# A change to a kernel

A Trainium2 kernel in raw Bass for eight cores. Each change is traced through the code before it is run; then its result is given, and at the end why.

## The inputs

From the reference program:

~~~python
kernel_name = 'mk_prb_d1_jaxref_1024_d5003a'
def setup_inputs(seed: int = 0):
    np.random.seed(seed)
    _w = jnp.asarray
    def _L0_attn_setup():
        import jax, jax.numpy as jnp
        import numpy as np
        N_HEAD = 16
        GAMMA_MIN = 0.9
        GAMMA_MAX = 0.999
        GN_EPS = 1e-05
        def _gammas(n_head):
            lo = float(np.log(1.0 - GAMMA_MAX))
            hi = float(np.log(1.0 - GAMMA_MIN))
            return 1.0 - jnp.exp(jnp.linspace(lo, hi, n_head, dtype=jnp.float32))
        key = jax.random.key(seed)
        ks = jax.random.split(key, 5)
        B, T, C = (2, 2048, 1024)
        scale = 0.02
        return {'x': jax.random.normal(ks[0], (B, T, C), dtype=jnp.float32), 'wq': jax.random.normal(ks[1], (C, C), dtype=jnp.float32) * scale, 'wk': jax.random.normal(ks[2], (C, C), dtype=jnp.float32) * scale, 'wv': jax.random.normal(ks[3], (C, C), dtype=jnp.float32) * scale, 'wo': jax.random.normal(ks[4], (C, C), dtype=jnp.float32) * scale, 'gn_w': jnp.ones((C,), dtype=jnp.float32), 'gn_b': jnp.zeros((C,), dtype=jnp.float32)}
    _L0_attn_in = _L0_attn_setup()
    def _L0_ffn_setup():
        import jax, jax.numpy as jnp
        import numpy as np
        DIM = 1024
        HIDDEN = 3072
        SCALE = 1.0 / 127.0
        def _dequant(w_int, dtype):
            return w_int.astype(dtype) * jnp.asarray(SCALE, dtype)
        key = jax.random.key(seed)
        k_x, k_g, k_u, k_d = jax.random.split(key, 4)
        x = jax.random.normal(k_x, (4, 2048, DIM), dtype=jnp.float32)
        w_gate = jax.random.randint(k_g, (HIDDEN, DIM), -127, 128, dtype=jnp.int32)
        w_up = jax.random.randint(k_u, (HIDDEN, DIM), -127, 128, dtype=jnp.int32)
        w_down = jax.random.randint(k_d, (DIM, HIDDEN), -127, 128, dtype=jnp.int32)
        return {'x': x, 'w_gate': w_gate, 'w_up': w_up, 'w_down': w_down}
    _L0_ffn_in = _L0_ffn_setup()
    _d = {
        "L0_attn_x": _L0_attn_in["x"],
        "L0_attn_wq": _L0_attn_in["wq"],
        "L0_attn_wk": _L0_attn_in["wk"],
        "L0_attn_wv": _L0_attn_in["wv"],
        "L0_attn_wo": _L0_attn_in["wo"],
        "L0_attn_gn_w": _L0_attn_in["gn_w"],
        "L0_attn_gn_b": _L0_attn_in["gn_b"],
        "L0_ffn_w_gate": _L0_ffn_in["w_gate"],
        "L0_ffn_w_up": _L0_ffn_in["w_up"],
        "L0_ffn_w_down": _L0_ffn_in["w_down"],
    }
    _x0 = _d["L0_attn_x"]
    _d["L0_attn_x"] = jax.random.normal(jax.random.fold_in(jax.random.key(seed), 1), (32, 2048, 1024), dtype=_x0.dtype)
    del _x0
    return _d
~~~

## The kernel

This version passes the check below. Parts that the changes do not touch are left out, as marked.

~~~python
import numpy as np
import ml_dtypes
from contextlib import ExitStack
import concourse.bass as bass
import concourse.mybir as mybir
from concourse.bass_utils import run_bass_kernel_spmd
F32 = mybir.dt.float32
BF16 = mybir.dt.bfloat16
I32 = mybir.dt.int32
AF = mybir.ActivationFunctionType
ALU = mybir.AluOpType
B, T, C, H, D, FF = 32, 2048, 1024, 16, 64, 3072
NCORES = 8
BSEQ = B // NCORES
NC4 = 4
NU = 16
NP = 32
NF = BSEQ * NC4
NW = 12
R = 5
NJ = 16
L_FM = 12
NCL = 3
PAIRS = (0, 2, 4, 6, 8, 12, 14, 10)
K_ORDER = tuple(j + i for j in PAIRS for i in range(2))
SUM_ORDER = (0, 1, 2, 3, 4, 5, 6, 12, 7, 13, 8, 14, 9, 15, 10, 11)
COMBINED = ((0, 2, 4), (1, 3, 5), (6, 7))
N_AT = {q: n for n, q in enumerate((0, 2, 4, 1, 3, 5, 6, 7))}
LN_EPS = 1e-5
GN_EPS = 1e-5
INV127 = 1.0 / 127.0
CONSTS = (("ident", [128, 128], BF16), ("dq", [128, 1024], F32), ("dk", [128, 1024], F32),
          ("mask", [128, 128], F32), ("gm", [128, 1024], F32), ("g128", [128, 8], F32),
          ("bd64", [128, 128], F32), ("av32", [128, 128], F32), ("mhalf", [128, 16], F32),
          ("gnw", [128, 8], F32), ("gnb", [128, 8], F32))
def _gammas():
    lo = float(np.log(1.0 - 0.999))
    hi = float(np.log(1.0 - 0.9))
    lin = np.linspace(lo, hi, H, dtype=np.float32)
    return (1.0 - np.exp(lin.astype(np.float64)))
def make_consts():
    g = _gammas()
    i = np.arange(128, dtype=np.float64)
    dq = np.zeros((128, 8, 128), dtype=np.float32)
    dk = np.zeros((128, 8, 128), dtype=np.float32)
    gm = np.zeros((128, 8, 128), dtype=np.float32)
    g128 = np.zeros((128, 8), dtype=np.float32)
    bd = np.zeros((128, 128), dtype=np.float32)
    for half in range(2):
        rows = slice(64 * half, 64 * half + 64)
        bd[rows, rows] = 1.0 / 64.0
        for pr in range(8):
            h = 2 * pr + half
            dq[rows, pr] = (g[h] ** i).astype(np.float32)
            dk[rows, pr] = (g[h] ** (-i)).astype(np.float32)
            gm[rows, pr, rows] = np.float32(g[h] ** 128)
            g128[rows, pr] = np.float32(g[h] ** 128)
    mask = np.triu(np.ones((128, 128), dtype=np.float32))
    return dict(dq=dq.reshape(128, 1024), dk=dk.reshape(128, 1024), gm=gm.reshape(128, 1024),
                g128=g128, bd64=bd, mask=mask,
                av32=np.tile(np.eye(32, dtype=np.float32) / 8.0, (4, 4)),
                mhalf=np.full((128, 16), -0.5, dtype=np.float32),
                ident=np.eye(128, dtype=np.float32).astype(ml_dtypes.bfloat16))
# ... lines 64 to 84 left out
def d_pe0(f):
    return 15 * min(f, NCL) + 21 * max(0, f - NCL)
def d_ev0(f):
    return 8 * min(f, NCL) + 14 * max(0, f - NCL)
def build_nc():
    nc = bass.Bass("TRN2", target_bir_lowering=False)
    dram = {}
    dram["x"] = nc.dram_tensor("x", [BSEQ * NC4, 4, 128, C], F32, kind="ExternalInput").ap()
    dram["xq"] = nc.dram_tensor("xq", [BSEQ * NC4, 4, 128, C], F32, kind="ExternalInput").ap()
    dram["wa"] = nc.dram_tensor("wa", [12, 128, 2048], F32, kind="ExternalInput").ap()
    dram["wgu"] = nc.dram_tensor("wgu", [NW, 128, 4096], I32, kind="ExternalInput").ap()
    dram["wd"] = nc.dram_tensor("wd", [6, 128, 4096], I32, kind="ExternalInput").ap()
    dram["wo"] = nc.dram_tensor("wo", [2, 128, 4096], F32, kind="ExternalInput").ap()
    for nm, shp, dt in CONSTS:
        dram[nm] = nc.dram_tensor(nm, shp, dt, kind="ExternalInput").ap()
    dram["out"] = nc.dram_tensor("out", [BSEQ * NC4, 4, 128, C], F32, kind="ExternalOutput").ap()
    for nm, n in (("s_a", 6), ("s_gu", NW), ("s_d", 8), ("s_n", 14)):
        dram[nm] = nc.dram_tensor(nm, [n, 128, 4096], BF16, kind="Internal").ap()
    with ExitStack() as ctx:
        def S(name, shape, dt):
            return ctx.enter_context(nc.sbuf_tensor("sb_" + name, shape, dt))
        xn = S("xn", [128, 4 * 4096], BF16)
        yt = S("yt", [128, 4 * 4096], BF16)
        ha = S("ha", [128, 24 * 512], BF16)
        ring = [S(f"ring{i}", [128, 4096], BF16) for i in range(R)]
        sums = S("sums", [128, 3 * 4096], BF16)
        xt = [S(f"xt{i}", [128, 1024], F32) for i in range(4)]
        xtm = [S(f"xtm{i}", [128, 1024], BF16) for i in range(2)]
        cst = {nm: S(nm, shp, dt) for nm, shp, dt in CONSTS}
        ul = S("ul", [128, 1024], F32)
        ut = [S(f"ut{i}", [128, 384], F32) for i in range(2)]
        rt = [S(f"rt{i}", [128, 384], BF16) for i in range(2)]
        rl = [S(f"rl{i}", [128, 1024], BF16) for i in range(2)]
        silu = [S(f"silu{i}", [128, 512], F32) for i in range(2)]
        st6 = S("st6", [128, 96], F32)
        lnw = S("lnw", [128, 32], F32)
        lnr = S("lnr", [128, 32], F32)
        lnq = S("lnq", [128, 16], F32)
        lnp = S("lnp", [128, 48], F32)
        gst = S("gst", [128, 192], F32)
        gmv = S("gmv", [128, 16], F32)
        gr = S("gr", [128, 16], F32)
        gs = S("gs", [128, 32], F32)
        ab = S("ab", [128, 24], F32)
        vt2 = S("vt2", [128, 1024], BF16)
        ident = cst["ident"]
        qh = [ha[:, 4096 + 512 * i:4096 + 512 * (i + 1)] for i in range(4)]
        kh = [ha[:, 6144 + 512 * i:6144 + 512 * (i + 1)] for i in range(2)]
        vt = [ha[:, 7168:8192], ha[:, 8192:9216], vt2[:]]
        ktm = [ha[:, 9216 + 512 * i:9216 + 512 * (i + 1)] for i in range(2)]
        at = [ha[:, 10240 + 1024 * i:10240 + 1024 * (i + 1)] for i in range(2)]
        pb = [ctx.enter_context(nc.psum_tensor(f"pb{i}", [128, 512], F32)) for i in range(8)]
        def sem(name):
            return ctx.enter_context(nc.semaphore(name))
        c_in = {nm: sem("c_" + nm) for nm, _, _ in CONSTS}
        c_rest = {nm: sem("c_rest_" + nm) for nm in ("dq", "dk", "gm")}
# ... lines 141 to 150 left out
        v_pe, q_pe, k_pe, t_pe, s_pe, kv_pe, y_pe, l_pe = (
            sem(n) for n in ("v_pe", "q_pe", "k_pe", "t_pe", "s_pe", "kv_pe", "y_pe", "l_pe"))
        g_pe, u_pe, d_pe, gm_pe = (sem(n) for n in ("g_pe", "u_pe", "d_pe", "gm_pe"))
        v_ev, t_ev, y_ev, g_ev, cast_a, na_ev = (
            sem(n) for n in ("v_ev", "t_ev", "y_ev", "g_ev", "cast_a", "na_ev"))
        q_ev, k_ev, s_ev, st_ev, bn_ev, h_ev, d_ev, ln_v, gn_v, z_ev, x_ev, s52_ev, s1_ev = (
            sem(n) for n in ("q_ev", "k_ev", "s_ev", "st_ev", "bn_ev", "h_ev", "d_ev", "ln_v", "gn_v", "z_ev",
                             "x_ev", "s52_ev", "s1_ev"))
        nv_ev = sem("nv_ev")
        r_ev, aff, ln_p, gn_p, yap, cast_p = (sem(n) for n in ("r_ev", "aff", "ln_p", "gn_p", "yap", "cast_p"))
# ... lines 161 to 173 left out
        def piece(j):
            b = piece_at[j]
            t = yt[:, 4096 * b:4096 * (b + 1)] if b < 4 else xn[:, 4096 * (b - 2):4096 * (b - 1)]
            return t.bitcast(F32)
        def piece_to(j):
            hf, part, kind = j // 6, j // 3 % 2, j % 3
            t = ring[kind][:] if hf == 0 else sums[:, 4096 * kind:4096 * (kind + 1)]
            return t.rearrange("p (k n) -> p k n", k=8)[:, :, 256 * part:256 * part + 256]
        def proj_w(kind, s, hf):
            i = ("v", "q", "k").index(kind)
            return ring[slot_of[(kind, s, 0)]][:] if hf == 0 else sums[:, 4096 * i:4096 * (i + 1)]
        def proj_in(kind, s, hf):
            return landed[(kind, s, 0)] if hf == 0 else (s_in[("v", "q", "k").index(kind)], 16 * s)
        def d_block(f, q, a, c):
            slot = ring[slot_of[("d", f, q)]]
            return slot[:].rearrange("p (j a c n) -> p j a c n", j=2, a=2, c=2)[:, :, a, c, :]
# ... lines 190 to 197 left out
        def wait_n_out(e, n):
            if n > 1:
                e.wait_ge(n_st[n % 2], 16 * (1 + n % 2) * (n // 2))
            else:
                e.wait_ge(a_st, 96)
                e.wait_ge(v_pe, 2 * NU)
                e.wait_ge(k_pe, NP)
                if n == 1:
                    e.wait_ge(r_ev, 2 * NP)
        def a_tile(f, m):
            if m < 24:
                return ha[:, 512 * m:512 * (m + 1)]
            o = 4096 * (f % NC4) + 512 * (m - 24)
            return yt[:, o:o + 512]
        def xn_at(c, kc):
            return xn[:, 4096 * c + 512 * kc:4096 * c + 512 * (kc + 1)]
        def quad(t, g):
            return t[:].rearrange("p (k g f) -> p k g f", k=8, g=4)[:, :, g, :]
        def a_ln_chunk(s, c):
            if s == 0:
                return c + 1 if c < 3 else None
            return 4 * s + 3 if c == 1 else None
        def f_ln_chunk(f):
            s, i = divmod(f, NC4)
            return 4 * (s + 1) + i - 1 if i > 0 and s + 1 < BSEQ else None
        def sync_program(e):
            def load_x(key, mt):
                kind, n = key
                i = xjob[key]
                if i > 0:
                    before, m = jobs[i - 1]
                    if before == "ln":
                        e.wait_ge(aff, 4 * m + mt + 1)
                    else:
                        e.wait_ge(out_st[mt], 16 * (m + 1))
                e.dma_start(out=xt[mt][:], in_=dram["xq" if kind == "ln" else "x"][n, mt]).then_inc(x_in[mt], 16)
            def const(nm):
                e.dma_start(out=cst[nm][:], in_=dram[nm]).then_inc(c_in[nm], 16)
            def const_first(nm):
                e.dma_start(out=cst[nm][:, 0:256], in_=dram[nm][:, 0:256]).then_inc(c_in[nm], 16)
            def const_rest(nm):
                e.dma_start(out=cst[nm][:, 256:1024], in_=dram[nm][:, 256:1024]).then_inc(c_rest[nm], 16)
            def raw(j):
                if j >= 6:
                    before = max(i for i in range(j) if piece_at[i] == piece_at[j])
                    e.wait_ge(*cast_of[before])
                e.dma_start(out=piece(j), in_=dram["wa"][j]).then_inc(raw_in[j], 16)
            def wait_released(key):
                kind, a, b = key
# ... lines 247 to 285 left out
            def sums_load(s, kind):
                e.wait_ge(d_pe, d_pe0(4 * s - 1) + (3, 12, 15)[kind])
                e.dma_start(out=sums[:, 4096 * kind:4096 * (kind + 1)],
                            in_=dram["s_a"][3 + kind]).then_inc(s_in[kind], 16)
# ... lines 290 to 302 left out
            raw(2)
            const_first("dk")
            const("mask")
            const("g128")
            const_first("gm")
            raw(3)
            load_x(("ln", 1), 0)
# ... lines 310 to 355 left out
        def gpsimd_program(e):
            def cast(j):
                e.wait_ge(raw_in[j], 16)
                e.tensor_copy(piece_to(j), piece(j).rearrange("p (k n) -> p k n", k=8)).then_inc(cast_p, 1)
            def stage(i):
                if i < NW:
                    dst, src, done = dram["s_gu"][i], dram["wgu"][i], staged_gu[i]
                else:
                    q = i - NW
                    src = dram["wo"][q - 5] if q in (5, 6) else dram["wd"][min(q, 5)]
                    dst, done = dram["s_d"][q], staged_d[q]
                e.dma_start(out=dst.rearrange("p (a n) -> a p n", a=4),
                            in_=src.rearrange("p (a n) -> a p n", a=4)).then_inc(done, 16)
            def ln_scale(n):
                e.wait_ge(ln_v, 23 * n + 23)
                e.tensor_tensor(lnp[:, 32:48], lnp[:, 16:32], cst["mhalf"][:], ALU.pow).then_inc(ln_p, 1)
                e.wait_ge(ln_p, n + 1)
            def ln_apply(n, mt):
                e.wait_ge(x_in[mt], 16 * (xjob[("ln", n)] + 1))
                if 4 * n + mt >= 2:
                    e.wait_ge(x_ev, 4 * n + mt - 1)
                for g in range(4):
                    i = 4 * mt + g
                    m = e.tensor_scalar(quad(xtm[mt % 2], g), quad(xt[mt], g), lnp[:, i:i + 1],
                                        lnp[:, 32 + i:33 + i], ALU.add, ALU.mult)
                m.then_inc(aff, 1)
            def state(s, p):
                c, pr = divmod(p, 8)
                pg = NP * s + p
                gmp = cst["gm"][:, 128 * pr:128 * (pr + 1)]
                if pg == 0:
                    e.wait_ge(c_in["gm"], 16)
                elif pg == 2:
                    e.wait_ge(c_rest["gm"], 16)
                e.wait_ge(st_ev, 4 * pg + 3)
                if pg >= 2:
                    e.wait_ge(y_pe, pg - 1)
                e.tensor_tensor(rt[p % 2][:].rearrange("p (s n) -> p s n", s=3),
                                ut[p % 2][:].rearrange("p (s n) -> p s n", s=3),
                                gmp.unsqueeze(1).to_broadcast([128, 3, 128]), ALU.mult).then_inc(r_ev, 1)
                e.wait_ge(st_ev, 4 * pg + 4)
                e.tensor_tensor(rl[c % 2][:, 128 * pr:128 * (pr + 1)], ul[:, 128 * pr:128 * (pr + 1)],
                                gmp, ALU.mult).then_inc(r_ev, 1)
            e.wait_ge(c_in["mhalf"], 16)
            ln_scale(0)
            for mt in range(4):
                ln_apply(0, mt)
            staged = 0
            for s in range(BSEQ):
# ... lines 405 to 425 left out
                        ln_apply(n, 3)
                state(s, NP - 2)
                state(s, NP - 1)
                while s == 0 and staged < NW + 8:
                    stage(staged)
                    staged += 1
                e.wait_ge(gn_v, 17 * s + 14)
                e.tensor_tensor(gs[:, 24:32], gs[:, 16:24], cst["mhalf"][:, 0:8], ALU.pow).then_inc(gn_p, 1)
                e.wait_ge(gn_v, 17 * s + 17)
                for c in range(NC4):
# ... lines 436 to 455 left out
        def scalar_program(e):
            def cast(j):
                e.wait_ge(raw_in[j], 16)
                e.activation(piece_to(j), piece(j).rearrange("p (k n) -> p k n", k=8),
                             AF.Copy).then_inc(cast_a, 1)
            def evac_v(s, u, i):
                ug = NU * s + u
                e.wait_ge(v_pe, 2 * ug + i + 1)
                e.activation(vt[ug % 3][:, 512 * i:512 * (i + 1)], pb[i][:], AF.Copy).then_inc(v_ev, 1)
            def evac_t(s, p):
                e.wait_ge(t_pe, NP * s + p + 1)
                e.activation(ktm[p % 2], pb[3][:], AF.Copy).then_inc(t_ev, 1)
            def evac_y(s, p):
                e.wait_ge(y_pe, NP * s + p + 1)
                e.activation(yt[:, 512 * p:512 * (p + 1)], pb[7][:], AF.Copy).then_inc(y_ev, 1)
            def negate(f, q):
                n = N_AT[q]
# ... lines 473 to 525 left out
        def vector_program(e):
# ... lines 527 to 531 left out
            def ln_sums(n):
# ... lines 533 to 541 left out
                e.wait_ge(ln_v, v0 + 19)
                e.tensor_add(lnr[:, 16:32].unsqueeze(2), w[:, :, 0:1], w[:, :, 1:2]).then_inc(ln_v, 1)
            def ln_params(n):
                v0 = 23 * n
                e.wait_ge(l_pe, n + 1)
                e.wait_ge(aff, 4 * n)
                e.tensor_scalar(lnp[:, 0:16], pb[3][:, 0:16], -1.0, 0.0, ALU.mult, ALU.add).then_inc(ln_v, 1)
                e.wait_ge(ln_v, v0 + 21)
                e.tensor_mul(lnq[:], lnp[:, 0:16], lnp[:, 0:16]).then_inc(ln_v, 1)
                e.wait_ge(ln_v, v0 + 22)
                e.scalar_tensor_tensor(lnp[:, 16:32], pb[3][:, 16:32], LN_EPS, lnq[:],
                                       ALU.add, ALU.subtract).then_inc(ln_v, 1)
            def turn(n, mt):
                c = n % NC4
                e.wait_ge(aff, 4 * n + mt + 1)
                if n in (2, 3) and mt == 0:
                    e.wait_ge(*cast_of[n + 2])
                    e.wait_ge(*cast_of[n + 7])
                e.transpose(xn[:, 4096 * c:4096 * (c + 1)].rearrange("p (k t) -> p k t", k=8)[
                    :, :, 128 * mt:128 * (mt + 1)], xtm[mt % 2][:].rearrange("p (k t) -> p k t", k=8)
                    ).then_inc(x_ev, 1)
            def evac_q(s, p):
                pr = p % 8
                if s == 0 and p in (0, 2):
                    e.wait_ge((c_in if p == 0 else c_rest)["dq"], 16)
                e.wait_ge(q_pe, NP * s + p + 1)
                e.tensor_mul(qh[p % 4].rearrange("p (s t) -> p s t", s=4),
                             pb[2 if p % 2 == 0 else 1][:].rearrange("p (s t) -> p s t", s=4),
                             cst["dq"][:, 128 * pr:128 * (pr + 1)].unsqueeze(1).to_broadcast([128, 4, 128])
                             ).then_inc(q_ev, 1)
            def evac_k(s, p):
                pr = p % 8
                if s == 0 and p in (0, 2):
                    e.wait_ge((c_in if p == 0 else c_rest)["dk"], 16)
                e.wait_ge(k_pe, NP * s + p + 1)
                e.tensor_mul(kh[p % 2].rearrange("p (s t) -> p s t", s=4),
                             pb[0 if p % 2 == 0 else 2][:].rearrange("p (s t) -> p s t", s=4),
                             cst["dk"][:, 128 * pr:128 * (pr + 1)].unsqueeze(1).to_broadcast([128, 4, 128])
                             ).then_inc(k_ev, 1)
            def evac_s(s, p):
                if s == 0 and p == 0:
                    e.wait_ge(c_in["mask"], 16)
                e.wait_ge(s_pe, NP * s + p + 1)
                for hh in range(2):
                    e.tensor_mul(at[p % 2][:, 512 * hh:512 * (hh + 1)].rearrange("p (s t) -> p s t", s=4),
                                 pb[5 + hh][:].rearrange("p (s t) -> p s t", s=4),
                                 cst["mask"][:].unsqueeze(1).to_broadcast([128, 4, 128])).then_inc(s_ev, 1)
            def state(s, p):
                pg = NP * s + p
                pr = p % 8
                if s == 0 and p == 0:
                    e.wait_ge(c_in["g128"], 16)
                if p < 8:
                    e.wait_ge(z_ev, 2 * s + 1)
                e.wait_ge(kv_pe, pg + 1)
                if pg >= 2:
                    e.wait_ge(r_ev, 2 * pg - 3)
                last = ul[:, 128 * pr:128 * (pr + 1)]
                for k in range(4):
                    if k > 0:
                        e.wait_ge(st_ev, 4 * pg + k)
                    src = last if k == 0 else ut[p % 2][:, 128 * (k - 1):128 * k]
                    dst = last if k == 3 else ut[p % 2][:, 128 * k:128 * (k + 1)]
                    e.scalar_tensor_tensor(dst, src, cst["g128"][:, pr:pr + 1], pb[4][:, 128 * k:128 * (k + 1)],
                                           ALU.mult, ALU.add).then_inc(st_ev, 1)
            def y_stats(s, p):
                c, pr = divmod(p, 8)
                o = 24 * pr + 6 * c
                e.wait_ge(y_ev, NP * s + p + 1)
                e.bn_stats(gst[:, o:o + 6], yt[:, 512 * p:512 * (p + 1)]).then_inc(bn_ev, 1)
# ... lines 612 to 679 left out
            for s in range(BSEQ):
                if s > 0:
                    e.wait_ge(r_ev, 2 * NP * s)
                    e.wait_ge(n_st[1], 32 * 4)
                e.memset(ul[:], 0.0).then_inc(z_ev, 1)
                e.memset(rl[1][:], 0.0).then_inc(z_ev, 1)
                for u in range(NU):
                    c, g = divmod(u, 4)
                    n = a_ln_chunk(s, c)
# ... lines 689 to 703 left out
                    evac_k(s, 2 * u)
                    if n is not None and g == (2 if n == 1 else 1):
                        ln_params(n)
                    evac_q(s, 2 * u + 1)
                    if u > 0:
                        state(s, 2 * u - 1)
                    evac_s(s, 2 * u)
                    if n == 1:
                        if g == 1:
                            ln_stats(n, 1)
# ... lines 714 to 737 left out
                for f in range(NC4 * s, NC4 * s + NC4):
                    n = f_ln_chunk(f)
                    i = f % NC4
                    for fm in range(24):
                        if i == 0 and fm == 1:
                            state(s, NP - 2)
                            evac_s(s, NP - 1)
                        if i == 0 and fm == 3:
                            state(s, NP - 1)
# ... lines 747 to 824 left out
        def tensor_program(e):
            def ln_mean(n):
                e.wait_ge(ln_v, 23 * n + 20)
                e.matmul(pb[3][:, 0:32], cst["av32"][:], lnr[:], start=True, stop=True).then_inc(l_pe, 1)
# ... lines 829 to 838 left out
            def proj_qk(kind, s, p, bank, done):
                c, pr = divmod(p, 8)
                w = proj_w(kind, s, pr // 4)
                for kc in range(8):
                    o = 512 * kc + 128 * (pr % 4)
                    m = e.matmul(pb[bank][:], w[:, o:o + 128], xn_at(c, kc), start=kc == 0, stop=kc == 7)
                m.then_inc(done, 1)
            def ret_t(s, p):
                e.wait_ge(k_ev, NP * s + p + 1)
                e.wait_ge(t_ev, NP * s + p)
                k = kh[p % 2]
                for b in range(4):
                    m = e.matmul(pb[3][:, 128 * b:128 * (b + 1)], k[:, 128 * b:128 * (b + 1)], ident[:],
                                 start=True, stop=True)
                m.then_inc(t_pe, 1)
            def ret_kv(s, p):
                pg = NP * s + p
                e.wait_ge(t_ev, pg + 1)
                e.wait_ge(st_ev, 4 * pg)
                v = vt[(pg // 2) % 3]
                for b in range(4):
                    m = e.matmul(pb[4][:, 128 * b:128 * (b + 1)], ktm[p % 2][:, 128 * b:128 * (b + 1)],
                                 v[:, 256 * b + 128 * (p % 2):256 * b + 128 * (p % 2) + 128],
                                 start=True, stop=True)
                m.then_inc(kv_pe, 1)
            def ret_cross(s, p):
                pg = NP * s + p
                c, pr = divmod(p, 8)
                e.wait_ge(y_ev, pg)
                e.wait_ge(z_ev, 2 * s + 2)
                e.wait_ge(r_ev, 2 * pg + 1)
                q = qh[p % 4]
                for b in range(4):
                    st = rl[(c + 1) % 2][:, 128 * pr:128 * (pr + 1)] if b == 0 else \
                        rt[p % 2][:, 128 * (b - 1):128 * b]
                    e.matmul(pb[7][:, 128 * b:128 * (b + 1)], st, q[:, 128 * b:128 * (b + 1)],
                             start=b == 0, stop=False, skip_group_check=True)
            def ret_inner(s, p):
                pg = NP * s + p
                e.wait_ge(s_ev, 2 * pg + 2)
                v = vt[(pg // 2) % 3]
                for b in range(4):
                    for hh in range(2):
                        o = 256 * b + 128 * (p % 2) + 64 * hh
                        m = e.matmul(pb[7][64 * hh:64 * hh + 64, 128 * b:128 * (b + 1)], v[:, o:o + 64],
                                     at[p % 2][:, 512 * hh + 128 * b:512 * hh + 128 * (b + 1)],
                                     start=False, stop=b == 3, skip_group_check=True)
                m.then_inc(y_pe, 1)
            def ret_s(s, p):
                pg = NP * s + p
                e.wait_ge(k_ev, pg + 1)
                e.wait_ge(q_ev, pg + 1)
                e.wait_ge(s_ev, 2 * pg)
                k = kh[p % 2]
                q = qh[p % 4]
                for b in range(4):
                    for hh in range(2):
                        part = slice(64 * hh, 64 * hh + 64)
                        m = e.matmul(pb[5 + hh][:, 128 * b:128 * (b + 1)], k[part, 128 * b:128 * (b + 1)],
                                     q[part, 128 * b:128 * (b + 1)], start=True, stop=True)
                m.then_inc(s_pe, 1)
            def retention(s, p):
                if 1 <= p <= NP:
                    ret_kv(s, p - 1)
                if p >= 2:
                    ret_cross(s, p - 2)
                if p < NP:
                    e.wait_ge(ln_v, 23 * l_done)
                    ret_t(s, p)
                if p >= 2:
                    ret_inner(s, p - 2)
                if p < NP:
                    ret_s(s, p)
            e.wait_ge(c_in["av32"], 16)
            ln_mean(0)
            l_done = 1
            e.wait_ge(c_in["ident"], 16)
            for s in range(BSEQ):
                for u in range(NU):
# ... lines 918 to 940 left out
                    proj_qk("q", s, 2 * u, 2, q_pe)
                    if n is not None and g == (2 if n == 1 else 1):
                        e.wait_ge(t_ev, 2 * ug)
                        ln_mean(n)
                        l_done += 1
                    e.wait_ge(v_ev, 2 * ug + 1)
                    if s == 0 and c == 0:
                        e.wait_ge(*cast_of[3 * g + 2])
                    elif c == 0 and g % 2 == 0:
                        e.wait_ge(*proj_in("k", s, g // 2))
                    proj_qk("k", s, 2 * u, 0, k_pe)
                    e.wait_ge(v_ev, 2 * ug + 2)
                    proj_qk("q", s, 2 * u + 1, 1, q_pe)
                    if u == 0 and s > 0:
                        e.wait_ge(d_ev, d_ev0(4 * s))
                    retention(s, 2 * u)
                    e.wait_ge(q_ev, 2 * ug + 1)
                    proj_qk("k", s, 2 * u + 1, 2, k_pe)
                for f in range(NC4 * s, NC4 * s + NC4):
                    i = f % NC4
                    for fm in range(24):
                        w, m2 = divmod(fm, 2)
                        for t, done in ((0, g_pe), (1, u_pe)):
# ... lines 964 to 988 left out
                            if i == 0:
                                if tile == 1:
                                    retention(s, NP - 1)
                                elif tile == 4:
                                    retention(s, NP)
                                elif tile == 7:
                                    retention(s, NP + 1)
                                elif tile == 14:
                                    e.wait_ge(t_ev, NP * (s + 1))
                                    e.wait_ge(c_in["bd64"], 16)
                                    e.wait_ge(gn_v, 17 * s + 11)
                                    e.matmul(pb[3][:, 0:16], cst["bd64"][:], gr[:], start=True,
                                             stop=True).then_inc(gm_pe, 1)
                    def plain(q):
                        e.wait_ge(*landed[("d", f, q)])
# ... lines 1004 to 1048 left out
                                         stop=step > 4 and 8 * half + pos == 15, skip_group_check=True)
                        return m
                    if i == 0:
                        e.wait_ge(st_ev, 4 * NP * (s + 1))
                        e.wait_ge(s_ev, 2 * NP * (s + 1))
                        e.wait_ge(y_ev, NP * (s + 1))
                    else:
                        e.wait_ge(d_ev, d_ev0(f))
                    if f < NCL:
                        e.wait_ge(ln_v, 23 * l_done)
                        if i == 0:
                            e.wait_ge(gn_v, 17 * s + 12)
# ... lines 1061 to 1086 left out
def _slabs(wT, cols):
    k, n = wT.shape
    a = wT.reshape(k // 128, 128, n // cols, cols).transpose(2, 1, 0, 3)
    return np.ascontiguousarray(a.reshape(n // cols, 128, (k // 128) * cols))
def _quads(wT):
    k, n = wT.shape
    a = wT.reshape(k // 512, 4, 128, n).transpose(0, 2, 1, 3)
    return np.ascontiguousarray(a.reshape(k // 512, 128, 4 * n))
# ... lines 1095 to 1111 left out
    for core in range(NCORES):
# ... lines 1113 to 1119 left out
~~~

## The check

Each version is built for the chip and then run in the instruction-level simulator with its race detector on. The run must end, and the outputs must be finite and agree with the reference within bounds. A version can fail by a data race, a semaphore race, a deadlock, NaN or inf, wrong values, a read of memory that it has not written, or a refusal by the build. The simulator fills memory that was never written with NaN and refuses most reads of bytes that still belong to an earlier tile.

## Change 1, to the kernel above

~~~diff
--- before.py
+++ after.py
@@ -29,8 +29,8 @@
 LN_EPS = 1e-5
 GN_EPS = 1e-5
 INV127 = 1.0 / 127.0
-CONSTS = (("ident", [128, 128], BF16), ("dq", [128, 1024], F32), ("dk", [128, 1024], F32),
-          ("mask", [128, 128], F32), ("gm", [128, 1024], F32), ("g128", [128, 8], F32),
+CONSTS = (("ident", [128, 128], BF16), ("dq", [128, 2048], F32), ("dk", [128, 2048], F32),
+          ("mask", [128, 256], F32), ("gm", [128, 1024], F32), ("g256", [128, 8], F32),
           ("bd64", [128, 128], F32), ("av32", [128, 128], F32), ("mhalf", [128, 16], F32),
           ("gnw", [128, 8], F32), ("gnb", [128, 8], F32))
 def _gammas():
@@ -40,11 +40,11 @@
     return (1.0 - np.exp(lin.astype(np.float64)))
 def make_consts():
     g = _gammas()
-    i = np.arange(128, dtype=np.float64)
-    dq = np.zeros((128, 8, 128), dtype=np.float32)
-    dk = np.zeros((128, 8, 128), dtype=np.float32)
+    i = np.arange(256, dtype=np.float64)
+    dq = np.zeros((128, 8, 256), dtype=np.float32)
+    dk = np.zeros((128, 8, 256), dtype=np.float32)
     gm = np.zeros((128, 8, 128), dtype=np.float32)
-    g128 = np.zeros((128, 8), dtype=np.float32)
+    g256 = np.zeros((128, 8), dtype=np.float32)
     bd = np.zeros((128, 128), dtype=np.float32)
     for half in range(2):
         rows = slice(64 * half, 64 * half + 64)
@@ -53,11 +53,12 @@
             h = 2 * pr + half
             dq[rows, pr] = (g[h] ** i).astype(np.float32)
             dk[rows, pr] = (g[h] ** (-i)).astype(np.float32)
-            gm[rows, pr, rows] = np.float32(g[h] ** 128)
-            g128[rows, pr] = np.float32(g[h] ** 128)
-    mask = np.triu(np.ones((128, 128), dtype=np.float32))
-    return dict(dq=dq.reshape(128, 1024), dk=dk.reshape(128, 1024), gm=gm.reshape(128, 1024),
-                g128=g128, bd64=bd, mask=mask,
+            gm[rows, pr, rows] = np.float32(g[h] ** 256)
+            g256[rows, pr] = np.float32(g[h] ** 256)
+    tri = np.triu(np.ones((128, 128), dtype=np.float32))
+    mask = np.ascontiguousarray(np.concatenate([tri, np.ones_like(tri)], axis=1))
+    return dict(dq=dq.reshape(128, 2048), dk=dk.reshape(128, 2048), gm=gm.reshape(128, 1024),
+                g256=g256, bd64=bd, mask=mask,
                 av32=np.tile(np.eye(32, dtype=np.float32) / 8.0, (4, 4)),
                 mhalf=np.full((128, 16), -0.5, dtype=np.float32),
                 ident=np.eye(128, dtype=np.float32).astype(ml_dtypes.bfloat16))
@@ -112,28 +113,29 @@
         xtm = [S(f"xtm{i}", [128, 1024], BF16) for i in range(2)]
         cst = {nm: S(nm, shp, dt) for nm, shp, dt in CONSTS}
         ul = S("ul", [128, 1024], F32)
-        ut = [S(f"ut{i}", [128, 384], F32) for i in range(2)]
-        rt = [S(f"rt{i}", [128, 384], BF16) for i in range(2)]
-        rl = [S(f"rl{i}", [128, 1024], BF16) for i in range(2)]
+        ut = [S(f"ut{i}", [128, 128], F32) for i in range(2)]
+        rt = [S(f"rt{i}", [128, 128], BF16) for i in range(2)]
+        rl = S("rl", [128, 1024], BF16)
         silu = [S(f"silu{i}", [128, 512], F32) for i in range(2)]
         st6 = S("st6", [128, 96], F32)
         lnw = S("lnw", [128, 32], F32)
         lnr = S("lnr", [128, 32], F32)
-        lnq = S("lnq", [128, 16], F32)
         lnp = S("lnp", [128, 48], F32)
         gst = S("gst", [128, 192], F32)
         gmv = S("gmv", [128, 16], F32)
         gr = S("gr", [128, 16], F32)
         gs = S("gs", [128, 32], F32)
         ab = S("ab", [128, 24], F32)
-        vt2 = S("vt2", [128, 1024], BF16)
         ident = cst["ident"]
         qh = [ha[:, 4096 + 512 * i:4096 + 512 * (i + 1)] for i in range(4)]
         kh = [ha[:, 6144 + 512 * i:6144 + 512 * (i + 1)] for i in range(2)]
-        vt = [ha[:, 7168:8192], ha[:, 8192:9216], vt2[:]]
+        vt = [ha[:, 7168:8192], ha[:, 8192:9216], ha[:, 2048:3072]]
         ktm = [ha[:, 9216 + 512 * i:9216 + 512 * (i + 1)] for i in range(2)]
         at = [ha[:, 10240 + 1024 * i:10240 + 1024 * (i + 1)] for i in range(2)]
+        ao = [ha[:, 3072 + 512 * i:3584 + 512 * i] for i in range(2)]
         pb = [ctx.enter_context(nc.psum_tensor(f"pb{i}", [128, 512], F32)) for i in range(8)]
+        t_out = pb[3][:].bitcast(BF16)[:, 0:512]
+        kv_out = [pb[3][:, 256 + 128 * k:384 + 128 * k] for k in range(2)]
         def sem(name):
             return ctx.enter_context(nc.semaphore(name))
         c_in = {nm: sem("c_" + nm) for nm, _, _ in CONSTS}
@@ -209,6 +211,8 @@
                 return ha[:, 512 * m:512 * (m + 1)]
             o = 4096 * (f % NC4) + 512 * (m - 24)
             return yt[:, o:o + 512]
+        def r_at(s, p):
+            return 2 * NP * s + (p + 1 if p < 2 else 2 * p - 1)
         def xn_at(c, kc):
             return xn[:, 4096 * c + 512 * kc:4096 * c + 512 * (kc + 1)]
         def quad(t, g):
@@ -234,9 +238,11 @@
             def const(nm):
                 e.dma_start(out=cst[nm][:], in_=dram[nm]).then_inc(c_in[nm], 16)
             def const_first(nm):
-                e.dma_start(out=cst[nm][:, 0:256], in_=dram[nm][:, 0:256]).then_inc(c_in[nm], 16)
+                w = 256 if nm == "gm" else 512
+                e.dma_start(out=cst[nm][:, 0:w], in_=dram[nm][:, 0:w]).then_inc(c_in[nm], 16)
             def const_rest(nm):
-                e.dma_start(out=cst[nm][:, 256:1024], in_=dram[nm][:, 256:1024]).then_inc(c_rest[nm], 16)
+                w = 256 if nm == "gm" else 512
+                e.dma_start(out=cst[nm][:, w:], in_=dram[nm][:, w:]).then_inc(c_rest[nm], 16)
             def raw(j):
                 if j >= 6:
                     before = max(i for i in range(j) if piece_at[i] == piece_at[j])
@@ -303,7 +309,7 @@
             raw(2)
             const_first("dk")
             const("mask")
-            const("g128")
+            const("g256")
             const_first("gm")
             raw(3)
             load_x(("ln", 1), 0)
@@ -387,15 +393,19 @@
                     e.wait_ge(c_in["gm"], 16)
                 elif pg == 2:
                     e.wait_ge(c_rest["gm"], 16)
-                e.wait_ge(st_ev, 4 * pg + 3)
+                e.wait_ge(st_ev, 2 * pg + 1)
                 if pg >= 2:
                     e.wait_ge(y_pe, pg - 1)
-                e.tensor_tensor(rt[p % 2][:].rearrange("p (s n) -> p s n", s=3),
-                                ut[p % 2][:].rearrange("p (s n) -> p s n", s=3),
-                                gmp.unsqueeze(1).to_broadcast([128, 3, 128]), ALU.mult).then_inc(r_ev, 1)
-                e.wait_ge(st_ev, 4 * pg + 4)
-                e.tensor_tensor(rl[c % 2][:, 128 * pr:128 * (pr + 1)], ul[:, 128 * pr:128 * (pr + 1)],
-                                gmp, ALU.mult).then_inc(r_ev, 1)
+                e.tensor_tensor(rt[p % 2][:], ut[p % 2][:], gmp, ALU.mult).then_inc(r_ev, 1)
+                if p >= 2:
+                    last_state(s, p - 2)
+            def last_state(s, p):
+                pg = NP * s + p
+                o = 128 * (p % 8)
+                e.wait_ge(st_ev, 2 * pg + 2)
+                e.wait_ge(y_pe, pg + 1)
+                e.tensor_tensor(rl[:, o:o + 128], ul[:, o:o + 128], cst["gm"][:, o:o + 128],
+                                ALU.mult).then_inc(r_ev, 1)
             e.wait_ge(c_in["mhalf"], 16)
             ln_scale(0)
             for mt in range(4):
@@ -426,6 +436,8 @@
                         ln_apply(n, 3)
                 state(s, NP - 2)
                 state(s, NP - 1)
+                last_state(s, NP - 2)
+                last_state(s, NP - 1)
                 while s == 0 and staged < NW + 8:
                     stage(staged)
                     staged += 1
@@ -464,7 +476,7 @@
                 e.activation(vt[ug % 3][:, 512 * i:512 * (i + 1)], pb[i][:], AF.Copy).then_inc(v_ev, 1)
             def evac_t(s, p):
                 e.wait_ge(t_pe, NP * s + p + 1)
-                e.activation(ktm[p % 2], pb[3][:], AF.Copy).then_inc(t_ev, 1)
+                e.activation(ktm[p % 2], t_out, AF.Copy).then_inc(t_ev, 1)
             def evac_y(s, p):
                 e.wait_ge(y_pe, NP * s + p + 1)
                 e.activation(yt[:, 512 * p:512 * (p + 1)], pb[7][:], AF.Copy).then_inc(y_ev, 1)
@@ -547,9 +559,9 @@
                 e.wait_ge(aff, 4 * n)
                 e.tensor_scalar(lnp[:, 0:16], pb[3][:, 0:16], -1.0, 0.0, ALU.mult, ALU.add).then_inc(ln_v, 1)
                 e.wait_ge(ln_v, v0 + 21)
-                e.tensor_mul(lnq[:], lnp[:, 0:16], lnp[:, 0:16]).then_inc(ln_v, 1)
+                e.tensor_mul(lnr[:, 0:16], lnp[:, 0:16], lnp[:, 0:16]).then_inc(ln_v, 1)
                 e.wait_ge(ln_v, v0 + 22)
-                e.scalar_tensor_tensor(lnp[:, 16:32], pb[3][:, 16:32], LN_EPS, lnq[:],
+                e.scalar_tensor_tensor(lnp[:, 16:32], pb[3][:, 16:32], LN_EPS, lnr[:, 0:16],
                                        ALU.add, ALU.subtract).then_inc(ln_v, 1)
             def turn(n, mt):
                 c = n % NC4
@@ -565,44 +577,46 @@
                 if s == 0 and p in (0, 2):
                     e.wait_ge((c_in if p == 0 else c_rest)["dq"], 16)
                 e.wait_ge(q_pe, NP * s + p + 1)
-                e.tensor_mul(qh[p % 4].rearrange("p (s t) -> p s t", s=4),
-                             pb[2 if p % 2 == 0 else 1][:].rearrange("p (s t) -> p s t", s=4),
-                             cst["dq"][:, 128 * pr:128 * (pr + 1)].unsqueeze(1).to_broadcast([128, 4, 128])
+                e.tensor_mul(qh[p % 4].rearrange("p (s t) -> p s t", s=2),
+                             pb[2 if p % 2 == 0 else 1][:].rearrange("p (s t) -> p s t", s=2),
+                             cst["dq"][:, 256 * pr:256 * (pr + 1)].unsqueeze(1).to_broadcast([128, 2, 256])
                              ).then_inc(q_ev, 1)
             def evac_k(s, p):
                 pr = p % 8
                 if s == 0 and p in (0, 2):
                     e.wait_ge((c_in if p == 0 else c_rest)["dk"], 16)
                 e.wait_ge(k_pe, NP * s + p + 1)
-                e.tensor_mul(kh[p % 2].rearrange("p (s t) -> p s t", s=4),
-                             pb[0 if p % 2 == 0 else 2][:].rearrange("p (s t) -> p s t", s=4),
-                             cst["dk"][:, 128 * pr:128 * (pr + 1)].unsqueeze(1).to_broadcast([128, 4, 128])
+                e.tensor_mul(kh[p % 2].rearrange("p (s t) -> p s t", s=2),
+                             pb[0 if p % 2 == 0 else 2][:].rearrange("p (s t) -> p s t", s=2),
+                             cst["dk"][:, 256 * pr:256 * (pr + 1)].unsqueeze(1).to_broadcast([128, 2, 256])
                              ).then_inc(k_ev, 1)
             def evac_s(s, p):
                 if s == 0 and p == 0:
                     e.wait_ge(c_in["mask"], 16)
                 e.wait_ge(s_pe, NP * s + p + 1)
                 for hh in range(2):
-                    e.tensor_mul(at[p % 2][:, 512 * hh:512 * (hh + 1)].rearrange("p (s t) -> p s t", s=4),
-                                 pb[5 + hh][:].rearrange("p (s t) -> p s t", s=4),
-                                 cst["mask"][:].unsqueeze(1).to_broadcast([128, 4, 128])).then_inc(s_ev, 1)
+                    e.tensor_mul(at[p % 2][:, 512 * hh:512 * (hh + 1)].rearrange("p (s t) -> p s t", s=2),
+                                 pb[5 + hh][:].rearrange("p (s t) -> p s t", s=2),
+                                 cst["mask"][:].unsqueeze(1).to_broadcast([128, 2, 256])).then_inc(s_ev, 1)
+                e.tensor_mul(ao[p % 2].rearrange("p (s t) -> p s t", s=4),
+                             pb[4][:].rearrange("p (s t) -> p s t", s=4),
+                             cst["mask"][:, 0:128].unsqueeze(1).to_broadcast([128, 4, 128])).then_inc(s_ev, 1)
             def state(s, p):
                 pg = NP * s + p
                 pr = p % 8
                 if s == 0 and p == 0:
-                    e.wait_ge(c_in["g128"], 16)
+                    e.wait_ge(c_in["g256"], 16)
                 if p < 8:
                     e.wait_ge(z_ev, 2 * s + 1)
                 e.wait_ge(kv_pe, pg + 1)
-                if pg >= 2:
-                    e.wait_ge(r_ev, 2 * pg - 3)
+                if p >= 2:
+                    e.wait_ge(r_ev, r_at(s, p - 2))
                 last = ul[:, 128 * pr:128 * (pr + 1)]
-                for k in range(4):
+                for k in range(2):
                     if k > 0:
-                        e.wait_ge(st_ev, 4 * pg + k)
-                    src = last if k == 0 else ut[p % 2][:, 128 * (k - 1):128 * k]
-                    dst = last if k == 3 else ut[p % 2][:, 128 * k:128 * (k + 1)]
-                    e.scalar_tensor_tensor(dst, src, cst["g128"][:, pr:pr + 1], pb[4][:, 128 * k:128 * (k + 1)],
+                        e.wait_ge(st_ev, 2 * pg + 1)
+                    src, dst = (last, ut[p % 2][:]) if k == 0 else (ut[p % 2][:], last)
+                    e.scalar_tensor_tensor(dst, src, cst["g256"][:, pr:pr + 1], kv_out[k],
                                            ALU.mult, ALU.add).then_inc(st_ev, 1)
             def y_stats(s, p):
                 c, pr = divmod(p, 8)
@@ -682,7 +696,7 @@
                     e.wait_ge(r_ev, 2 * NP * s)
                     e.wait_ge(n_st[1], 32 * 4)
                 e.memset(ul[:], 0.0).then_inc(z_ev, 1)
-                e.memset(rl[1][:], 0.0).then_inc(z_ev, 1)
+                e.memset(rl[:], 0.0).then_inc(z_ev, 1)
                 for u in range(NU):
                     c, g = divmod(u, 4)
                     n = a_ln_chunk(s, c)
@@ -704,9 +718,9 @@
                     evac_k(s, 2 * u)
                     if n is not None and g == (2 if n == 1 else 1):
                         ln_params(n)
-                    evac_q(s, 2 * u + 1)
                     if u > 0:
                         state(s, 2 * u - 1)
+                    evac_q(s, 2 * u + 1)
                     evac_s(s, 2 * u)
                     if n == 1:
                         if g == 1:
@@ -739,8 +753,9 @@
                     n = f_ln_chunk(f)
                     i = f % NC4
                     for fm in range(24):
+                        if i == 0 and fm == 0:
+                            state(s, NP - 2)
                         if i == 0 and fm == 1:
-                            state(s, NP - 2)
                             evac_s(s, NP - 1)
                         if i == 0 and fm == 3:
                             state(s, NP - 1)
@@ -844,71 +859,76 @@
                     m = e.matmul(pb[bank][:], w[:, o:o + 128], xn_at(c, kc), start=kc == 0, stop=kc == 7)
                 m.then_inc(done, 1)
             def ret_t(s, p):
-                e.wait_ge(k_ev, NP * s + p + 1)
-                e.wait_ge(t_ev, NP * s + p)
+                pg = NP * s + p
+                e.wait_ge(k_ev, pg + 1)
+                e.wait_ge(t_ev, pg)
+                e.wait_ge(st_ev, 2 * pg)
                 k = kh[p % 2]
                 for b in range(4):
-                    m = e.matmul(pb[3][:, 128 * b:128 * (b + 1)], k[:, 128 * b:128 * (b + 1)], ident[:],
-                                 start=True, stop=True)
+                    m = e.transpose(t_out[:, 128 * b:128 * (b + 1)], k[:, 128 * b:128 * (b + 1)], ident[:])
                 m.then_inc(t_pe, 1)
             def ret_kv(s, p):
                 pg = NP * s + p
+                e.wait_ge(ln_v, 23 * l_done)
                 e.wait_ge(t_ev, pg + 1)
-                e.wait_ge(st_ev, 4 * pg)
+                e.wait_ge(st_ev, 2 * pg)
                 v = vt[(pg // 2) % 3]
                 for b in range(4):
-                    m = e.matmul(pb[4][:, 128 * b:128 * (b + 1)], ktm[p % 2][:, 128 * b:128 * (b + 1)],
+                    m = e.matmul(kv_out[b // 2], ktm[p % 2][:, 128 * b:128 * (b + 1)],
                                  v[:, 256 * b + 128 * (p % 2):256 * b + 128 * (p % 2) + 128],
-                                 start=True, stop=True)
+                                 start=b % 2 == 0, stop=b % 2 == 1, skip_group_check=True)
                 m.then_inc(kv_pe, 1)
             def ret_cross(s, p):
                 pg = NP * s + p
                 c, pr = divmod(p, 8)
                 e.wait_ge(y_ev, pg)
                 e.wait_ge(z_ev, 2 * s + 2)
-                e.wait_ge(r_ev, 2 * pg + 1)
+                e.wait_ge(r_ev, r_at(s, p))
                 q = qh[p % 4]
-                for b in range(4):
-                    st = rl[(c + 1) % 2][:, 128 * pr:128 * (pr + 1)] if b == 0 else \
-                        rt[p % 2][:, 128 * (b - 1):128 * b]
-                    e.matmul(pb[7][:, 128 * b:128 * (b + 1)], st, q[:, 128 * b:128 * (b + 1)],
+                for b in range(2):
+                    st = rl[:, 128 * pr:128 * (pr + 1)] if b == 0 else rt[p % 2][:]
+                    e.matmul(pb[7][:, 256 * b:256 * (b + 1)], st, q[:, 256 * b:256 * (b + 1)],
                              start=b == 0, stop=False, skip_group_check=True)
             def ret_inner(s, p):
                 pg = NP * s + p
-                e.wait_ge(s_ev, 2 * pg + 2)
+                e.wait_ge(s_ev, 3 * pg + 3)
                 v = vt[(pg // 2) % 3]
                 for b in range(4):
                     for hh in range(2):
                         o = 256 * b + 128 * (p % 2) + 64 * hh
-                        m = e.matmul(pb[7][64 * hh:64 * hh + 64, 128 * b:128 * (b + 1)], v[:, o:o + 64],
-                                     at[p % 2][:, 512 * hh + 128 * b:512 * hh + 128 * (b + 1)],
+                        i = 512 * hh + 128 * b if b % 2 == 0 else 256 * hh + 64 * (b - 1)
+                        w, a = (256, at[p % 2][:, i:i + 256]) if b % 2 == 0 else (128, ao[p % 2][:, i:i + 128])
+                        m = e.matmul(pb[7][64 * hh:64 * hh + 64, 128 * b:128 * b + w], v[:, o:o + 64], a,
                                      start=False, stop=b == 3, skip_group_check=True)
                 m.then_inc(y_pe, 1)
-            def ret_s(s, p):
+            def score(p, hh, b):
+                part = slice(64 * hh, 64 * hh + 64)
+                w = 256 if b % 2 == 0 else 128
+                bank, o = (pb[5 + hh], 128 * b) if b % 2 == 0 else (pb[4], 256 * hh + 64 * (b - 1))
+                return e.matmul(bank[:, o:o + w], kh[p % 2][part, 128 * b:128 * (b + 1)],
+                                qh[p % 4][part, 128 * b:128 * b + w], start=True, stop=True)
+            def ret_s_first(s, p):
                 pg = NP * s + p
                 e.wait_ge(k_ev, pg + 1)
                 e.wait_ge(q_ev, pg + 1)
-                e.wait_ge(s_ev, 2 * pg)
-                k = kh[p % 2]
-                q = qh[p % 4]
-                for b in range(4):
-                    for hh in range(2):
-                        part = slice(64 * hh, 64 * hh + 64)
-                        m = e.matmul(pb[5 + hh][:, 128 * b:128 * (b + 1)], k[part, 128 * b:128 * (b + 1)],
-                                     q[part, 128 * b:128 * (b + 1)], start=True, stop=True)
+                e.wait_ge(s_ev, 3 * pg)
+                for hh, b in ((0, 0), (1, 0), (0, 1), (1, 2), (0, 3)):
+                    score(p, hh, b)
+            def ret_s_second(s, p):
+                e.wait_ge(t_pe, NP * s + p + 1)
+                for hh, b in ((1, 1), (0, 2), (1, 3)):
+                    m = score(p, hh, b)
                 m.then_inc(s_pe, 1)
             def retention(s, p):
-                if 1 <= p <= NP:
-                    ret_kv(s, p - 1)
                 if p >= 2:
                     ret_cross(s, p - 2)
                 if p < NP:
-                    e.wait_ge(ln_v, 23 * l_done)
+                    ret_s_first(s, p)
                     ret_t(s, p)
                 if p >= 2:
                     ret_inner(s, p - 2)
                 if p < NP:
-                    ret_s(s, p)
+                    ret_s_second(s, p)
             e.wait_ge(c_in["av32"], 16)
             ln_mean(0)
             l_done = 1
@@ -941,6 +961,7 @@
                     proj_qk("q", s, 2 * u, 2, q_pe)
                     if n is not None and g == (2 if n == 1 else 1):
                         e.wait_ge(t_ev, 2 * ug)
+                        e.wait_ge(st_ev, 2 * (2 * ug - 1))
                         ln_mean(n)
                         l_done += 1
                     e.wait_ge(v_ev, 2 * ug + 1)
@@ -949,6 +970,8 @@
                     elif c == 0 and g % 2 == 0:
                         e.wait_ge(*proj_in("k", s, g // 2))
                     proj_qk("k", s, 2 * u, 0, k_pe)
+                    if u > 0:
+                        ret_kv(s, 2 * u - 1)
                     e.wait_ge(v_ev, 2 * ug + 2)
                     proj_qk("q", s, 2 * u + 1, 1, q_pe)
                     if u == 0 and s > 0:
@@ -956,6 +979,7 @@
                     retention(s, 2 * u)
                     e.wait_ge(q_ev, 2 * ug + 1)
                     proj_qk("k", s, 2 * u + 1, 2, k_pe)
+                    ret_kv(s, 2 * u)
                 for f in range(NC4 * s, NC4 * s + NC4):
                     i = f % NC4
                     for fm in range(24):
@@ -989,12 +1013,15 @@
                             if i == 0:
                                 if tile == 1:
                                     retention(s, NP - 1)
+                                elif tile == 3:
+                                    ret_kv(s, NP - 1)
                                 elif tile == 4:
                                     retention(s, NP)
                                 elif tile == 7:
                                     retention(s, NP + 1)
                                 elif tile == 14:
                                     e.wait_ge(t_ev, NP * (s + 1))
+                                    e.wait_ge(st_ev, 2 * NP * (s + 1))
                                     e.wait_ge(c_in["bd64"], 16)
                                     e.wait_ge(gn_v, 17 * s + 11)
                                     e.matmul(pb[3][:, 0:16], cst["bd64"][:], gr[:], start=True,
@@ -1049,8 +1076,8 @@
                                          stop=step > 4 and 8 * half + pos == 15, skip_group_check=True)
                         return m
                     if i == 0:
-                        e.wait_ge(st_ev, 4 * NP * (s + 1))
-                        e.wait_ge(s_ev, 2 * NP * (s + 1))
+                        e.wait_ge(st_ev, 2 * NP * (s + 1))
+                        e.wait_ge(s_ev, 3 * NP * (s + 1))
                         e.wait_ge(y_ev, NP * (s + 1))
                     else:
                         e.wait_ge(d_ev, d_ev0(f))
~~~

### Trace

**Step 1. Hunks in order.**
- Constants: `dq`, `dk` become 2048 wide, `mask` 256 wide, `g128` becomes `g256`, decay exponents run to 255.
- Buffers: `ut`, `rt` shrink to 128 columns, `rl` becomes one tensor, `lnq` and `vt2` go. `vt[2]` and `ao` move into `ha[:, 2048:4096]`. `t_out` and `kv_out` share `pb[3]`.
- `r_at`: new `r_ev` counts.
- Sync: first and rest pieces split at 512 for `dq`, `dk`.
- GpSimd: one `rt` product per pair, plus a delayed `last_state`.
- Scalar: `evac_t` reads `t_out`.
- Vector: `lnr[:, 0:16]` as scratch, two-chunk evacuations, three `s_ev` increments, two `st_ev` increments, `state` moved earlier.
- Tensor: real transposes, accumulating `ret_kv`, wide cross and inner products, scores split over `pb[4..6]`, `ret_kv` moved out of `retention`, new `st_ev` waits.

**Step 2. Space.** In bytes per partition: xn and yt 65536, ha 24576, ring 40960, sums 24576, xt 16384, xtm 4096. The constants take 256+8192+8192+1024+4096+32+512+512+64+32+32 = 22944. Then ul 4096, ut 1024, rt 512, rl 2048, silu 4096, small statistics 384+128+128+192+768+64+64+128+96 = 1952. The total is 212800. The Trainium skill's SBUF page leaves about 208 KiB = 212992 after the descriptor scratch. All sizes are multiples of 32, so it fits, by a narrow margin.

**Step 3. Constants and arithmetic.** Does the longer decay overflow? 0.9^-255 is about 4.6e11 and 0.9^255 about 2e-12, both normal in fp32 and bf16. Masked scores stay finite and are multiplied by 0. The recurrence `U = g256*U + kv`, with `rt = gm*U`, keeps its form with 256 for 128. The first 512 columns of `dq` serve pr 0 and 1, and p = 2 waits for `c_rest`.

**Step 4. Scores.** For b = 0 and 2 the key block meets 256 queries in `pb[5+hh]` at columns 0 and 256; mask [tri, ones] twice fits. For b = 1 and 3, `o = 256*hh + 64*(b-1)` gives 0, 128, 256, 384 in `pb[4]`, with tri four times. `ret_inner` reads the same offsets and writes columns 128b. The two lists cover all eight (hh, b).

Can different row tiles collide in `pb[4]`? `ret_s_first` writes it only with hh = 0, and `ret_s_second` with hh = 1 after `e.wait_ge(t_pe, NP * s + p + 1)`. The Trainium skill's TensorE page says matmuls complete in program order, so the transpose's increment follows the hh = 0 writes. `pb[5]` sees only hh = 0 and `pb[6]` only hh = 1. No collision.

**Step 5. `pb[7]`.** Cross b = 0 starts and clears the bank. Cross b = 1 finds clear bits in columns 256–511 and overwrites. All inner products then add. The `y_ev` wait protects the old result.

**Step 6. `pb[3]`.** `t_out` occupies bytes 0–1023, the two `kv_out` bytes 1024–2047. The output is bf16 like its input, with even aligned runs, so the transpose lands properly. In `ret_kv`, b = 0 starts and b = 1 adds; b = 2 starts and clears bits, but not the finished data of `kv_out[0]`; b = 3 adds. No transpose falls between them.

Bank users: `ret_t(p)` waits `t_ev >= pg` and `st_ev >= 2*pg`; `ret_kv(p)` waits `t_ev >= pg+1`. Thus ScalarE's read ends before kv writes, and VectorE's ends before the next transpose. `ln_mean` waits `st_ev >= 2*(2*ug-1)`: at u = 2 that is 6, states 0–2, and `ret_kv(2)` was the last kv writer. `ret_kv(3)` then waits `ln_v >= 23*l_done`. The group-norm matmul waits `st_ev >= 64*(s+1)`. Every neighbour is ordered.

**Step 7. `r_ev`.** GpSimd counts: rt0 = 1, rt1 = 2, rt2 = 3, last0 = 4, rt3 = 5, last1 = 6. At p = 31, rt31 = 61 and last29 = 62; last30 and last31 make 64. `r_at` gives 1, 2, 3, 5, ..., 61. The boundary wait `2*NP*s` agrees.
- `ret_cross(8)` needs last0 (4) and waits 15.
- `state(8)` on VectorE overwrites ul slice 0 after `r_at(6)` = 11, past last0.
- `last_state(p)` overwrites `rl` only after `y_pe >= pg+1`, when cross p has read it.
- `ut[p%2]` is rewritten after rt of p-2. For p < 2, the sequence-boundary wait covers it.

**Step 8. Same-engine reads.** k = 1 in `state` waits `st_ev >= 2*pg+1` before reading `ut`. The slice of `ul` from p-8 is covered because `kv_pe` follows `ret_kv`'s `st_ev` wait. `lnr[:, 0:16]` is overwritten after `l_pe`, when the matmul has read it, and read back after `v0+22`.

**Step 9. `ha` overlays.** `vt[2]` is a-tiles 4 and 5; `ao` is 6 and 7. Are they still read in the FFN? At s = 2, unit 47 uses `vt[2]`, and p = 31 uses `ao[1]` in `retention(NP+1)` at tile 7. If tiles count gate and up in turn, u_pe for fm 4 is tile 9, later in TensorE order, so hidden tiles 4–7 written after that increment are safe. The formula for `tile` and that write are left out. At the next sequence ScalarE writes `vt` after `v_pe`, and VectorE writes `ao` after `s_pe`, both behind the down matmuls.
`ao[p%2]` is reused after `s_pe`, issued behind `ret_inner(p-2)`. `vt` for unit ug replaces unit ug-3, whose last inner product is in `retention(2ug-3)`, earlier.

**Step 10. Deadlock.** `ret_t(2u)` needs state 2u-1. TensorE issues k(2u), then `ret_kv(2u-1)`, before it. VectorE runs `evac_k(2u)`, any `ln_params`, then `state(2u-1)`: no circle. The earlier `ln_v` wait needs nothing from q(2u+1).

Tail: state 30 runs at fm 0 before `evac_s(31)`. `ret_kv(31)` at tile 3 feeds state 31 at fm 3. `last_state(29)` needs `y_pe` 30 from tile 1; cross 31 needs `r_ev` 61, reachable before tile 7. The placement of `evac_t`, even `state` calls and odd `retention` calls is left out, so those orders remain open.

**Step 11. `s_ev`.** Three increments per pair match waits 3pg, 3pg+3 and 3*NP*(s+1). `pb[4]` is handed to the down phase by the last, and taken back after `d_ev0(4*s)`, before `retention(s, 0)`.

**Step 12. Weighing.** No printed line fails. The riskiest new access is the `pb[4]` sharing by two row tiles, closed by the `t_pe` wait in `ret_s_second`. Next come `pb[3]` sharing, closed by the `st_ev` and `t_ev` waits, and the narrow space margin. Hidden engine orders and any hidden use of `rl` as a list leave some doubt. The forecast is a pass.

Verdict before the run: it passes the check (chance of passing: 81 in 100).

### Result

The version passed the check. It also gave the right result on a Trainium2 chip.

## Why change 1 passed

A near version failed with a data race:

~~~text
PsumBankConflict: PSUM bank conflict (core 0): PE WRITE(pb4) and the earlier PE WRITE(pb4) both use PSUM bank 4, partitions 0-31, and nothing orders them: the earlier instruction is PE instruction #62 and engine PE is only synchronized with PE instructions through #49. PSUM collision: two Tensor Engine matmuls from different row tiles (stationary operands at SBUF partitions 0 and 64, tiling mode 64x128) write the same PSUM bank quadrant (partitions 0-127 and 0-127) without ordering. The PE array runs different row tiles of one tiling mode concurrently; on trn2 this is NRT error 1004 (PSUM_COLLISION) at 4 or more fp32 columns per matmul and silently wrong sums at 1-2 columns.
[cut]
~~~

From that version to this one:

~~~diff
--- before.py
+++ after.py
@@ -916,4 +916,5 @@
                     score(p, hh, b)
             def ret_s_second(s, p):
+                e.wait_ge(t_pe, NP * s + p + 1)
                 for hh, b in ((1, 1), (0, 2), (1, 3)):
                     m = score(p, hh, b)
~~~

The easiest place to break is `pb[4]`, which takes scores from both row halves: `score(p, 0, 1)` and `score(p, 0, 3)` use stationary rows from partition 0, while `score(p, 1, 1)` and `score(p, 1, 3)` use rows from partition 64. All four write all 128 output partitions, so disjoint columns do not separate them. The Trainium skill's PSUM page says different row tiles may not access one bank at the same time and leaves the ordering to software. Issue order on the one engine is not enough.

Here `ret_s_first` writes the bank only from the first half. `ret_t` follows, and its last transpose increments `t_pe`. `e.wait_ge(t_pe, NP * s + p + 1)` then holds the second-half writes. The TensorE page's in-order completion makes that increment cover the earlier scores. The next pair's first-half writes wait on `e.wait_ge(s_ev, 3 * pg)`, after the second-half scores were evacuated.

The near version differs only by lacking the `t_pe` wait. Its message reports two PE writes to `pb4`, stationary operands at partitions 0 and 64, the earlier one #62, with PE synchronized only through #49. The later write is likely `score(p, 1, 1)`, since the message gives no number for it. The version with the wait passed the check and was right on the chip; the near version on a chip is not run.

The trace in hindsight. The forecast was right. Step 4 decided it: it found the two row tiles in `pb[4]` and closed them with the `t_pe` wait, the very line the near version lacks. The recount agrees on 212800 bytes, `r_at` up to 61, 64 `r_ev` increments per sequence and three `s_ev` increments per pair. Step 9 rested on left-out lines for the hidden-tile writes and the tile numbering, and step 10 left the calls of `evac_t`, even `state` and odd `retention` open. The pass settles the space, deadlock and value doubts for this version, and the detector found no race in those orders; the chip run only adds a right result.

To carry over. When matmuls of one tiling mode whose stationary operands start at different partition halves are moved into one PSUM bank quadrant, check for an explicit drain or a semaphore wait on TensorE between the two groups, on an increment carried by the first group's last matmul or by a later TensorE matmul or transpose, or on an increment of an engine that has waited for such a one (as `s_ev` here), since issue order and disjoint columns do not order them.
